# A change to a kernel

A Trainium2 kernel in raw Bass. Each change is traced through the code before it is run; then its result is given, and at the end why.

## The inputs

The reference program's inputs, by name, type and shape:

~~~text
L0_attn_x: float32 [16, 256, 128]
L0_attn_in_proj_w: float32 [512, 128]
L0_attn_conv_w: float32 [256, 1, 4]
L0_attn_conv_b: float32 [256]
L0_attn_x_proj_w: float32 [40, 256]
L0_attn_dt_proj_w: float32 [256, 8]
L0_attn_dt_proj_b: float32 [256]
L0_attn_A_log: float32 [256, 16]
L0_attn_D: float32 [256]
L0_attn_out_proj_w: float32 [128, 256]
L0_attn_ln1_g: float32 [128]
L0_attn_ln1_b: float32 [128]
L0_attn_ln2_g: float32 [128]
L0_attn_ln2_b: float32 [128]
L0_attn_ffn_w1: float32 [512, 128]
L0_attn_ffn_b1: float32 [512]
L0_attn_ffn_w2: float32 [128, 512]
L0_attn_ffn_b2: float32 [128]
L0_ffn_Wg: float32 [8, 128, 512]
L0_ffn_Wu: float32 [8, 128, 512]
L0_ffn_Wd: float32 [8, 512, 128]
~~~

## The kernel

This version passes the check below. Parts that the changes do not touch are left out, as marked.

~~~python
from contextlib import ExitStack
import concourse.bass as bass
from concourse import mybir
F32 = mybir.dt.float32
F32R = mybir.dt.float32r
ALU = mybir.AluOpType
ACT = mybir.ActivationFunctionType
P = 128
EPS = 1e-5
DMA = 16
PACK = {}
_at = 0
# ... lines 13 to 17 left out
def build(nc, x, packed, win, xproj, dtproj, wout, w1, w2, ffn_b2, wg, wu, wd, out):
    B, L, DM = x.shape
    NE, _, FF = wg.shape
    NS = 16
    TOK = 512
    NCH = B * L // TOK
    NJ = TOK // P
    NB = TOK // L
    DI = win.shape[1] // 2
    NT = DI // P
# ... lines 28 to 38 stand in the diff
    DT0 = 2 * BC
    XP = DT0 + DTR
    x_view = x.rearrange("(c b) (h p) d -> c p (b h) d", b=NB, p=P)
    out_view = out.rearrange("(c b) (h p) d -> c p (b h) d", b=NB, p=P)
    with ExitStack() as ctx:
        def sb(name, shape, dt=F32):
            return ctx.enter_context(nc.sbuf_tensor(name, shape, dt))
        def ps(name, shape):
            return ctx.enter_context(nc.psum_tensor(name, shape, F32))
        def sem(name):
            return ctx.enter_context(nc.semaphore(name))
        par = sb("par", [P, PACKED])
        a_neg = sb("a_neg", [P, NT, NS])
        win_sb = sb("win_sb", [P, 2 * DI])
        xproj_sb = sb("xproj_sb", [P, NT, XP])
        dtproj_sb = sb("dtproj_sb", [XP, DI])
        wout_sb = sb("wout_sb", [P, NT, DM])
        w1_sb = sb("w1_sb", [P, FFT * P])
        w2_sb = sb("w2_sb", [P, FFT, DM])
        b2_rows = sb("b2_rows", [P, DM])
        wg_hi = sb("wg_hi", [P, NE, FF], F32R)
        wg_lo = sb("wg_lo", [P, NE, FF], F32R)
# ... lines 61 to 74 stand in the diff
        bcdt = sb("bcdt", [XP, TOK])
# ... lines 76 to 81 stand in the diff
        dA = sb("dA", [P, DA_RING, NT, NB, L])
# ... lines 83 to 101 stand in the diff
        ve = sb("ve", [P, 4, NJ])
        rstd = sb("rstd", [P, 4, NJ])
        ps_g = ps("ps_g", [P, GU_RING, TOK])
        ps_u = ps("ps_u", [P, GU_RING, TOK])
        ps_y = ps("ps_y", [P, TOK])
        ps_b = ps("ps_b", [P, TOK])
        ps_c = ps("ps_c", [P, TOK])
        ps_m = ps("ps_m", [P, TOK])
        def col(name, k=0):
# ... lines 111 to 117 stand in the diff
        ln_var = [sem(f"ln_var{k}") for k in range(4)]
        ln_rstd = [sem(f"ln_rstd{k}") for k in range(4)]
        ln_done = [sem(f"ln_done{k}") for k in range(4)]
        aggr_held = sem("aggr_held")
        m_full, m_free = sem("m_full"), sem("m_free")
        xi_ready = sem("xi_ready")
        conv_taps = sem("conv_taps")
        xc_ready = sem("xc_ready")
        sp_abs = sem("sp_abs")
        sp_exps = sem("sp_exps")
        sp_logs = sem("sp_logs")
# ... lines 129 to 135 stand in the diff
        y_begun = sem("y_begun")
        y2_ready = sem("y2_ready")
        x1_ready = sem("x1_ready")
        x_hi_ready = sem("x_hi_ready")
        gu_full, silu_ready, hm_ready, down_done = (
            sem("gu_full"), sem("silu_ready"), sem("hm_ready"), sem("down_done"))
        yT_ready = sem("yT_ready")
        def wait(eng, s, value):
            if not (isinstance(value, int) and value <= 0):
# ... lines 145 to 155 stand in the diff
            before = sum(has(j, off) for j in range(-1, i) for _, _, off in M_USES)
            names = [n for _, n, off in M_USES if has(i, off)]
            return before + names.index(name) + 1
        ITER = list(range(-1, NCH + 2))
        def pipeline(eng, body):
            for i in ITER:
                if i < LOOP0 or i >= LOOP1:
                    body(i)
                elif i == LOOP0:
# ... lines 165 to 170 stand in the diff
            sp.dma_start(xf[:, :, :], x_view[0, :, :, :]).then_inc(xf_loaded, DMA)
            sp.dma_start(par[:, :], packed).then_inc(par_loaded, DMA)
            sp.dma_start(win_sb[:, :], win).then_inc(small_loaded, DMA)
            sp.dma_start(xproj_sb[:, :, :], xproj.rearrange("(k p) n -> p k n", p=P)).then_inc(small_loaded, DMA)
            sp.dma_start(dtproj_sb[DT0:XP, :], dtproj).then_inc(small_loaded, DMA)
            sp.dma_start(wout_sb[:, :, :], wout.rearrange("(k p) n -> p k n", p=P)).then_inc(small_loaded, DMA)
# ... lines 177 to 193 stand in the diff
                if has(i, -2):
                    sp.wait_ge(m_free, m_count(i, "turn4"))
                    sp.dma_start(out_view[bass.ds(i - 2, 1), :, :, :].rearrange("c p j d -> p (c j) d"), res[:, :, :]).then_inc(stored, DMA)
# ... lines 197 to 202 stand in the diff
            sp.wait_ge(stored, DMA * NCH)
        @block.tensor
        def _(pe):
            mm = nc.tensor.matmul
            def m_begin(i, name):
                wait(pe, m_free, m_count(i, name) - 1)
            def turn(dst, src):
# ... lines 210 to 224 stand in the diff
                r = k % GU_RING
                g = c * UNITS + k
                if k == 0:
                    wait(pe, m_free, m_count(c + 1, "turn3"))
                if isinstance(c, int) and c == 0 and f == 0 and e % 2 == 0:
                    pe.wait_ge(stage_lo, N_STAGE)
                wait(pe, hm_ready, g - GU_RING + 1)
                for bank, hi, lo in ((ps_g, wg_hi, wg_lo), (ps_u, wu_hi, wu_lo)):
                    cols = slice(f * P, (f + 1) * P)
                    mm(bank[:, r, :], hi[:, e, cols], x_hi[:, :], start=True, stop=False)
                    mm(bank[:, r, :], hi[:, e, cols], x_lo[:, :], start=False, stop=False)
                    last = mm(bank[:, r, :], lo[:, e, cols], x_hi[:, :], start=False, stop=True)
                last.then_inc(gu_full, 1)
            def down(c, k):
                e, f = divmod(k, FT)
                if k == 0:
                    wait(pe, yT_ready, c)
                    if isinstance(c, int) and c == 0:
                        pe.wait_ge(wd_loaded, DMA)
                    mm(ps_y[:, :], ident_r[:, :], x_hi[:, :], start=True, stop=False)
                    mm(ps_y[:, :], ident_r[:, :], x_lo[:, :], start=False, stop=False)
                wait(pe, hm_ready, c * UNITS + k + 1)
                mm(ps_y[:, :], wd_sb[:, e, f, :], hm[:, k % HM_RING, :], start=False,
                   stop=(k == UNITS - 1)).then_inc(down_done, 1)
            def misc(i, name):
                m_begin(i, name)
                if name in ("z0", "z1"):
                    t = int(name[1])
                    mm(ps_m[:, :], win_sb[:, DI + t * P:DI + (t + 1) * P], xnT[:, :],
                       start=True, stop=True).then_inc(m_full, 1)
                elif name in ("xi0", "xi1"):
                    if name == "xi0":
                        wait(pe, m_free, m_count(i, "turn1"))
                    t = int(name[2])
                    mm(ps_m[:, :], win_sb[:, t * P:(t + 1) * P], xnT[:, :],
                       start=True, stop=True).then_inc(m_full, 1)
                elif name == "turn1":
                    wait(pe, ln_done[0], i + 2)
                    turn(ps_m, xn1[:, :, :].rearrange("p j d -> p (j d)")).then_inc(m_full, 1)
                elif name == "x_proj":
                    wait(pe, xc_ready, 2 * (i + 2))
                    for t in range(NT):
                        last = mm(ps_m[0:XP, :], xproj_sb[:, t, :], xc[:, t, :], start=(t == 0), stop=(t == NT - 1))
                    last.then_inc(m_full, 1)
                elif name in ("dt0", "dt1"):
                    t = int(name[2])
                    wait(pe, m_free, m_count(i, "x_proj"))
                    mm(ps_m[:, :], dtproj_sb[DT0:XP, t * P:(t + 1) * P], bcdt[DT0:XP, :],
                       start=True, stop=True).then_inc(m_full, 1)
                elif name == "out_proj":
                    wait(pe, y2_ready, i)
                    for j in range(NJ):
                        for t in range(NT):
                            last = mm(ps_m[:, j * P:(j + 1) * P], y2[:, t, j * P:(j + 1) * P], wout_sb[:, t, :],
                                      start=(t == 0), stop=(t == NT - 1))
                    last.then_inc(m_full, 1)
                elif name in ("turn2", "turn3"):
                    k = int(name[4]) - 1
                    wait(pe, ln_done[k], i)
                    turn(ps_m, xn2[:, :, :].rearrange("p j d -> p (j d)")).then_inc(m_full, 1)
                elif name.startswith("ffn1_"):
                    t = int(name[5])
                    wait(pe, m_free, m_count(i, "turn2"))
                    mm(ps_m[:, :], w1_sb[:, t * P:(t + 1) * P], hT[:, :], start=True, stop=True).then_inc(m_full, 1)
                elif name == "ffn2":
                    wait(pe, m_free, m_count(i, "ffn1_3"))
                    for j in range(NJ):
                        for t in range(FFT):
                            last = mm(ps_m[:, j * P:(j + 1) * P], fh[:, t, j * P:(j + 1) * P], w2_sb[:, t, :],
                                      start=(t == 0), stop=(t == FFT - 1))
# ... lines 295 to 316 stand in the diff
        @block.scalar
        def _(act):
            fn = nc.scalar.activation
            def m_wait(i, name):
                act.wait_ge(m_full, m_count(i, name))
            def exps(c, n):
                g = c * NS + n
                wait(act, scanned, g - DA_RING + 1)
                for t in range(NT):
                    last = fn(dA[:, n % DA_RING, t, :, 1:L],
                              dt[:, t, :].rearrange("p (b l) -> p b l", b=NB)[:, :, 1:L],
                              ACT.Exp, scale=a_neg[:, t, n:n + 1])
                last.then_inc(dA_ready, 1)
            def burst(i, q):
                c, n0 = (i, (q + 1) * BURST) if q < 3 else (i + 1, 0)
                if q == 3:
# ... lines 333 to 341 stand in the diff
                g = c * UNITS + k
                act.wait_ge(gu_full, g + 1)
                wait(act, hm_ready, g - SG_RING + 1)
                fn(sg[:, k % SG_RING, :], ps_g[:, k % GU_RING, :], ACT.Silu).then_inc(silu_ready, 1)
            def copy_b(c, n):
                g = c * NS + n
                act.wait_ge(b_spread, g + 1)
                wait(act, w_ready, g - 1)
                fn(b_rep[:, n % 2, :], ps_b[:, :], ACT.Copy).then_inc(b_copied, 1)
            def begin_y(i):
                wait(act, y2_ready, i)
                for t in range(NT):
                    fn(y[:, t, :], xc[:, t, :], ACT.Copy, scale=col("D", t)).then_inc(y_begun, 1)
            def misc(i, name):
                m_wait(i, name)
                if name in ("z0", "z1"):
                    t = int(name[1])
                    wait(act, y2_ready, i)
                    fn(sz[:, t, :], ps_m[:, :], ACT.Silu).then_inc(m_free, 1)
                elif name == "turn1":
                    fn(xnT[:, :], ps_m[:, :], ACT.Identity, scale=col("g1"), bias=col("b1")).then_inc(m_free, 1)
                elif name in ("xi0", "xi1"):
                    t = int(name[2])
                    wait(act, sp_rest, 2 * (i + 1))
                    wait(act, u_ready, i + 1)
                    v = ps_m[:, :].rearrange("p (b l) -> p b l", b=NB)
                    fn(xi[:, t, :, TAPS - 1:], v, ACT.Copy).then_inc(xi_ready, 1)
                    fn(xc[:, t, :].rearrange("p (b l) -> p b l", b=NB), v, ACT.Copy,
                       scale=col("conv_w", TAPS * t + TAPS - 1)).then_inc(m_free, 1)
                elif name == "x_proj":
                    wait(act, bc_lo, i + 1)
                    fn(bcdt[:, :], ps_m[0:XP, :], ACT.Copy).then_inc(m_free, 1)
                elif name in ("dt0", "dt1"):
                    t = int(name[2])
                    if t == 0:
                        wait(act, dt_ready, i + 1)
                        if has(i, -1):
                            wait(act, m_full, m_count(i, "ffn2"))
                    fn(sp_exp[:, t, :], ps_m[:, :], ACT.Abs, bias=col("dt_b", t)).then_inc(sp_abs, 1)
                    fn(sp_relu[:, t, :], ps_m[:, :], ACT.Relu, bias=col("dt_b", t)).then_inc(m_free, 1)
                elif name == "turn2":
                    fn(hT[:, :], ps_m[:, :], ACT.Identity, scale=col("g2"), bias=col("b2")).then_inc(m_free, 1)
                elif name.startswith("ffn1_"):
                    t = int(name[5])
                    if t == 0 and has(i, 0):
                        wait(act, dt_ready, i + 1)
                    fn(fh[:, t, :], ps_m[:, :], ACT.Relu, bias=col("ffn_b1", t)).then_inc(m_free, 1)
# ... lines 389 to 439 stand in the diff
            def ln_stats(k, c, src):
                for j in range(NJ):
                    last = nc.vector.bn_stats(stats[:, k, j, :], src[:, j * P:(j + 1) * P])
                last.then_inc(ln_steps[k], 1)
                dve.wait_ge(ln_steps[k], 2 * c + 1)
                dve.sem_inc(aggr_held, 1)
                for j in range(NJ):
                    last = nc.vector.bn_aggr(mv[:, k, j, :], stats[:, k, j, :])
                last.then_inc(ln_steps[k], 1)
                dve.wait_ge(ln_steps[k], 2 * c + 2)
                ts(ve[:, k, :], mv[:, k, :, 1], EPS, None, ALU.add).then_inc(ln_var[k], 1)
            def ln_norm(k, c, dst, src):
                dve.wait_ge(ln_rstd[k], c + 1)
                for j in range(NJ):
# ... lines 454 to 459 stand in the diff
                g = i * NS + n
                dve.wait_ge(dA_ready, g + 1)
                dve.wait_ge(w_ready, g + 1)
                wait(dve, y_added, g)
# ... lines 464 to 469 stand in the diff
                dve.wait_ge(read_out, g + 1)
                if n == 0:
                    dve.wait_ge(y_begun, 2 * (i + 1))
                tt(y[:, :, :], y[:, :, :], h[:, :, :], ALU.add).then_inc(y_added, 1)
# ... lines 474 to 480 stand in the diff
                tt(flat(x1), flat(xb), ps_m[:, :], ALU.add).then_inc(m_free, 1)
                dve.wait_ge(m_free, m_count(i, "out_proj"))
                ln_stats(1, i - 1, flat(x1))
            def residual2(i):
                tt(flat(x1), flat(x1), flat(xb), ALU.add).then_inc(x1_ready, 1)
                dve.wait_ge(x1_ready, 3 * (i - 1) + 1)
                tt(x1[:, :, :], x1[:, :, :], b2_rows[:, :].unsqueeze(1).to_broadcast([P, NJ, DM]), ALU.add).then_inc(x1_ready, 2)
            def residual3(i):
                dve.wait_ge(x1_ready, 3 * i)
                dve.wait_ge(m_full, m_count(i, "ffn2"))
                tt(flat(x1), flat(x1), ps_m[:, :], ALU.add).then_inc(m_free, 1)
                dve.wait_ge(m_free, m_count(i, "ffn2"))
                ln_stats(2, i - 1, flat(x1))
            def conv(i, t):
                dve.wait_ge(m_free, m_count(i, f"xi{t}"))
                acc = xc[:, t, :].rearrange("p (b l) -> p b l", b=NB)
                for k in range(TAPS - 1):
                    if k:
                        dve.wait_ge(conv_taps, (TAPS - 1) * (2 * (i + 1) + t) + k)
                    stt(acc, xi[:, t, :, k:k + L], col("conv_w", TAPS * t + k), acc,
                        ALU.mult, ALU.add).then_inc(conv_taps, 1)
            def times(c, k):
                g = c * UNITS + k
                dve.wait_ge(silu_ready, g + 1)
                wait(dve, down_done, g - HM_RING + 1)
# ... lines 506 to 512 stand in the diff
            def body(i):
# ... lines 514 to 560 stand in the diff
            ts(a_neg[:, :, :], a_neg[:, :, :], -1.0, None, ALU.mult).then_inc(a_made, 1)
            pipeline(dve, body)
        @block.gpsimd
        def _(pool):
            tt = nc.gpsimd.tensor_tensor
            def rsqrt(k, c):
                pool.wait_ge(ln_var[k], c + 1)
                tt(rstd[:, k, :], ve[:, k, :], minus_half[:, :], ALU.pow).then_inc(ln_rstd[k], 1)
            def dbx(c, n):
                g = c * NS + n
                pool.wait_ge(b_copied, g + 1)
                wait(pool, scanned, g - W_RING + 1)
                if n == 0:
# ... lines 574 to 629 stand in the diff
           L0_ffn_Wg, L0_ffn_Wu, L0_ffn_Wd):
    import numpy as np
    import concourse.bacc as bacc
    from concourse.bass_utils import run_bass_kernel_spmd
    def channels(a, tail=1):
        a = np.asarray(a).reshape(-1, P, tail)
# ... lines 636 to 645 left out
    arrays = {
# ... lines 647 to 655 left out
        "wg": np.asarray(L0_ffn_Wg), "wu": np.asarray(L0_ffn_Wu), "wd": np.asarray(L0_ffn_Wd),
# ... lines 657 to 665 left out
~~~

## The check

Each version is built for the chip and then run in the instruction-level simulator with its race detector on. The run must end, and the outputs must be finite and agree with the reference within bounds. A version can fail by a data race, a semaphore race, a deadlock, NaN or inf, wrong values, a read of memory that it has not written, or a refusal by the build. The simulator fills memory that was never written with NaN and refuses most reads of bytes that still belong to an earlier tile.

## Change 1, to the kernel above

~~~diff
--- before.py
+++ after.py
@@ -28,11 +28,12 @@
     TAPS = 4
     FT = FF // P
     UNITS = NE * FT
-    HALF = UNITS // 2
     FFT = w1.shape[1] // P
     SLOTS = UNITS
-    DA_RING, W_RING, GU_RING, SG_RING, HM_RING = 8, 2, 2, 2, 4
+    SWITCH = 20
+    DA_RING, W_RING, GU_RING, SG_RING, HM_RING = 8, 2, 2, 2, 8
     BURST = 4
+    BURST_AT = (4, 12, 20, 28)
     assert SLOTS == 2 * NS and DM == P and DA_RING == 2 * BURST
     BC = 2 * NS
     DTR = dtproj.shape[0]
@@ -61,14 +62,16 @@
         wu_hi = sb("wu_hi", [P, NE, FF], F32R)
         wu_lo = sb("wu_lo", [P, NE, FF], F32R)
         wd_sb = sb("wd_sb", [P, NE, FT, DM])
-        w_stage = sb("w_stage", [P, 2, FF])
         ident = sb("ident", [P, P])
         ident_r = sb("ident_r", [P, P], F32R)
         pick = sb("pick", [2 * BC, BC])
         pick_r = sb("pick_r", [2 * BC, BC], F32R)
         minus_half = sb("minus_half", [P, NJ])
+        one = sb("one", [P, 1])
         xf = sb("xf", [P, NJ, DM])
-        xn1 = sb("xn1", [P, NJ, DM])
+        xn1_hT = sb("xn1_hT", [P, TOK])
+        xn1 = xn1_hT[:, :].rearrange("p (j d) -> p j d", d=DM)
+        hT = xn1_hT
         xnT = sb("xnT", [P, TOK])
         xi = sb("xi", [P, NT, NB, L + TAPS - 1])
         xc = sb("xc", [P, NT, TOK])
@@ -76,6 +79,7 @@
         sp_relu = sb("sp_relu", [P, NT, TOK])
         sz = sb("sz", [P, NT, TOK])
         bc = sb("bc", [2 * BC, TOK], F32R)
+        bc_late = sb("bc_late", [2 * BC, TOK], F32R)
         dt = sb("dt", [P, NT, TOK])
         u = sb("u", [P, NT, TOK])
         b_rep = sb("b_rep", [P, 2, TOK])
@@ -83,19 +87,19 @@
         w = sb("w", [P, W_RING, NT, TOK])
         h = sb("h", [P, NT, TOK])
         y = sb("y", [P, NT, TOK])
-        y2 = sb("y2", [P, NT, TOK])
         xb = sb("xb", [P, NJ, DM])
         x1 = sb("x1", [P, NJ, DM])
         xn2 = sb("xn2", [P, NJ, DM])
-        hT = sb("hT", [P, TOK])
         fh = sb("fh", [P, FFT, TOK])
         sp_exp = fh[:, 0:NT, :]
         sp_log = fh[:, NT:2 * NT, :]
+        y2 = fh[:, 0:NT, :]
         x_hi = sb("x_hi", [P, TOK], F32R)
         x_lo = sb("x_lo", [P, TOK], F32R)
         sg = sb("sg", [P, SG_RING, TOK])
         hm = sb("hm", [P, HM_RING, TOK])
-        yT = sb("yT", [P, TOK])
+        yT = xn2[:, :, :].rearrange("p j d -> p (j d)")
+        w_stage = hm[:, :, :].rearrange("p (r e) f -> p r e f", e=2)
         res = sb("res", [P, NJ, DM])
         stats = sb("stats", [P, 4, NJ, 6])
         mv = sb("mv", [P, 4, NJ, 2])
@@ -111,7 +115,7 @@
             return par[:, PACK[name][0] + k:PACK[name][0] + k + 1]
         par_loaded, small_loaded, wd_loaded = sem("par_loaded"), sem("small_loaded"), sem("wd_loaded")
         stage_loaded, stage_hi, stage_lo = sem("stage_loaded"), sem("stage_hi"), sem("stage_lo")
-        ident_steps, consts_made, a_exp, a_made = sem("ident_steps"), sem("consts_made"), sem("a_exp"), sem("a_made")
+        ident_steps, consts_made, halves_made, a_exp, a_made = sem("ident_steps"), sem("consts_made"), sem("halves_made"), sem("a_exp"), sem("a_made")
         ring_zeroed, pads_zeroed = sem("ring_zeroed"), sem("pads_zeroed")
         xf_loaded, xb_loaded, stored = sem("xf_loaded"), sem("xb_loaded"), sem("stored")
         ln_steps = [sem(f"ln_steps{k}") for k in range(4)]
@@ -129,7 +133,7 @@
         sp_rest = sem("sp_rest")
         sp_round = sem("sp_round")
         dt_ready, u_ready = sem("dt_ready"), sem("u_ready")
-        bc_hi, bc_lo = sem("bc_hi"), sem("bc_lo")
+        bc_hi, bc_lo, bc_kept = sem("bc_hi"), sem("bc_lo"), sem("bc_kept")
         b_spread, c_spread, b_copied = sem("b_spread"), sem("c_spread"), sem("b_copied")
         dA_ready, w_ready = sem("dA_ready"), sem("w_ready")
         scanned, read_out, y_added = sem("scanned"), sem("read_out"), sem("y_added")
@@ -145,11 +149,11 @@
                 eng.wait_ge(s, value)
         def has(i, off):
             return not isinstance(i, int) or 0 <= i + off < NCH
-        M_USES = [(0, "z0", 0), (1, "z1", 0), (2, "out_proj", -1), (3, "turn1", 1), (4, "xi0", 1),
-                  (5, "turn2", -1), (6, "ffn1_0", -1), (7, "ffn1_1", -1), (8, "ffn1_2", -1),
-                  (9, "ffn1_3", -1), (10, "xi1", 1), (11, "ffn2", -1), (13, "x_proj", 1),
-                  (14, "turn3", -1), (16, "dt0", 1), (17, "dt1", 1), (20, "turn4", -2)]
-        LOOP0, LOOP1 = 2, NCH - 1
+        M_USES = [(0, "z0", 0), (1, "z1", 0), (2, "turn1", 1), (3, "out_proj", -1), (4, "xi0", 1),
+                  (7, "xi1", 1), (8, "turn2", -1), (9, "ffn1_0", -1), (10, "ffn1_1", -1), (11, "ffn1_2", -1),
+                  (12, "ffn1_3", -1), (15, "ffn2", -1), (16, "x_proj", 1), (17, "dt0", 1), (18, "dt1", 1),
+                  (19, "turn3", -1), (24, "turn4", -2)]
+        LOOP0, LOOP1 = 2, NCH - 2
         def m_count(i, name):
             if not isinstance(i, int):
                 return m_count(LOOP0, name) + (i - LOOP0) * len(M_USES)
@@ -165,6 +169,15 @@
                     with eng.Fori(LOOP0, LOOP1) as r:
                         body(r)
         N_STAGE = 2 * NE // 2
+        STAGE_RING = HM_RING // 2
+        def stage_piece(i, k):
+            at = {(0, 3 * p + 1): p for p in range(N_STAGE)}
+            return at.get((i, k)) if isinstance(i, int) else None
+        def unit_at(k):
+            return (-2, UNITS - SWITCH + k) if k < SWITCH else (-1, k - SWITCH)
+        def down_slot(j):
+            burst = min(b for b in BURST_AT + (BURST_AT[0] + SLOTS,) if b > j)
+            return burst + 2 if burst - j <= 3 else burst if burst - j <= 5 else j + 6
         block = ctx.enter_context(nc.Block())
         @block.sync
         def _(sp):
@@ -177,17 +190,20 @@
             sp.dma_start(w1_sb[:, :], w1).then_inc(small_loaded, DMA)
             sp.dma_start(w2_sb[:, :, :], w2.rearrange("(k p) n -> p k n", p=P)).then_inc(small_loaded, DMA)
             sp.dma_start(b2_rows[:, :], ffn_b2).then_inc(small_loaded, DMA)
-            for s in range(N_STAGE):
+            def load_piece(s):
                 src = (wg, wu)[s // (NE // 2)]
                 e = 2 * (s % (NE // 2))
-                wait(sp, stage_lo, s)
-                sp.dma_start(w_stage[:, :, :], src[e:e + 2, :, :].rearrange("e p f -> p e f")).then_inc(stage_loaded, DMA)
-                if s == 1:
-                    sp.dma_start(wd_sb[:, :, :, :], wd.rearrange("e (k p) d -> p e k d", p=P)).then_inc(wd_loaded, DMA)
+                wait(sp, stage_lo, s - STAGE_RING + 1)
+                sp.dma_start(w_stage[:, s % STAGE_RING, :, :], src[e:e + 2, :, :].rearrange("e p f -> p e f")).then_inc(stage_loaded, DMA)
+            for s in range(STAGE_RING):
+                load_piece(s)
+            sp.wait_ge(ln_done[0], 1)
+            sp.dma_start(xf[:, :, :], x_view[1, :, :, :]).then_inc(xf_loaded, DMA)
+            sp.dma_start(wd_sb[:, :, :, :], wd.rearrange("e (k p) d -> p e k d", p=P)).then_inc(wd_loaded, DMA)
             def body(i):
-                if has(i, 2):
-                    wait(sp, ln_done[0], i + 2)
-                    sp.dma_start(xf[:, :, :], x_view[bass.ds(i + 2, 1), :, :, :].rearrange("c p j d -> p (c j) d")).then_inc(xf_loaded, DMA)
+                if has(i, 3):
+                    wait(sp, ln_done[0], i + 3)
+                    sp.dma_start(xf[:, :, :], x_view[bass.ds(i + 3, 1), :, :, :].rearrange("c p j d -> p (c j) d")).then_inc(xf_loaded, DMA)
                 if has(i, -1):
                     wait(sp, x1_ready, 3 * (i - 1))
                     sp.dma_start(xb[:, :, :], x_view[bass.ds(i - 1, 1), :, :, :].rearrange("c p j d -> p (c j) d")).then_inc(xb_loaded, DMA)
@@ -197,6 +213,9 @@
             for i in ITER:
                 if i < LOOP0 or i >= LOOP1 - 1:
                     body(i)
+                    if i == -1:
+                        for s in range(STAGE_RING, N_STAGE):
+                            load_piece(s)
                 elif i == LOOP0:
                     with sp.Fori(LOOP0, LOOP1 - 1) as r:
                         body(r)
@@ -210,15 +229,17 @@
                 for j in range(NJ):
                     last = nc.tensor.transpose(dst[:, j * P:(j + 1) * P], src[:, j * P:(j + 1) * P], ident[:, :])
                 return last
-            def spread(c, n):
-                g = c * NS + n
+            def spread_b(c, n):
                 if n == 0:
                     wait(pe, bc_lo, c + 1)
-                wait(pe, b_copied, g)
+                wait(pe, b_copied, c * NS + n)
                 mm(ps_b[:, :], pick_r[:, n:n + 1].to_broadcast([2 * BC, P]), bc[:, :],
                    start=True, stop=True).then_inc(b_spread, 1)
-                wait(pe, read_out, g)
-                mm(ps_c[:, :], pick_r[:, NS + n:NS + n + 1].to_broadcast([2 * BC, P]), bc[:, :],
+            def spread_c(c, n):
+                if n == 0:
+                    wait(pe, bc_kept, c + 1)
+                wait(pe, read_out, c * NS + n)
+                mm(ps_c[:, :], pick_r[:, NS + n:NS + n + 1].to_broadcast([2 * BC, P]), bc_late[:, :],
                    start=True, stop=True).then_inc(c_spread, 1)
             def up(c, k):
                 e, f = divmod(k, FT)
@@ -295,22 +316,26 @@
                     last.then_inc(m_full, 1)
                 elif name == "turn4":
                     wait(pe, yT_ready, i - 1)
-                    turn(ps_m, yT[:, :]).then_inc(m_full, 1)
+                    turn(ps_m, yT).then_inc(m_full, 1)
             def body(i):
                 for k in range(SLOTS):
-                    uo, uk = (-2, HALF + k) if k < HALF else (-1, k - HALF)
-                    if has(i, uo):
-                        up(i + uo, uk)
-                    if k % 2 == 1 and k < SLOTS - 1 and has(i, 0):
-                        spread(i, (k + 1) // 2)
-                    if k == SLOTS - 1 and has(i, 1):
-                        spread(i + 1, 0)
+                    if k % 2 == 0:
+                        c, n = (0, k // 2 + 1) if k < SLOTS - 2 else (1, 0)
+                        if has(i, c):
+                            spread_b(i + c, n)
+                    elif has(i, 0):
+                        spread_c(i, k // 2)
+                    for j in range(k - SLOTS, k):
+                        if j + SLOTS > 0 and (down_slot(j) if j >= 0 else down_slot(j + SLOTS) - SLOTS) == k:
+                            off, unit = unit_at(j) if j >= 0 else (-2, j + SLOTS - SWITCH)
+                            if has(i, off):
+                                down(i + off, unit)
+                    off, unit = unit_at(k)
+                    if has(i, off):
+                        up(i + off, unit)
                     for slot, name, off in M_USES:
                         if slot == k and has(i, off):
                             misc(i, name)
-                    do, dk = (-2, HALF + k - 2) if k < HALF + 2 else (-1, k - HALF - 2)
-                    if has(i, do):
-                        down(i + do, dk)
             pe.wait_ge(consts_made, 3)
             pe.wait_ge(small_loaded, 7 * DMA)
             pipeline(pe, body)
@@ -333,9 +358,10 @@
                     wait(act, dt_ready, i + 2)
                 for n in range(n0, n0 + BURST):
                     exps(c, n)
-            def softplus_logs(i):
+            def softplus_exp(i):
                 act.wait_ge(sp_abs, 2 * (i + 2))
                 fn(sp_exp, sp_exp, ACT.Exp, scale=-1.0).then_inc(sp_exps, 1)
+            def softplus_log(i):
                 act.wait_ge(sp_exps, i + 2)
                 fn(sp_log, sp_exp, ACT.Ln, bias=1.0).then_inc(sp_logs, 1)
             def silu(c, k):
@@ -389,51 +415,50 @@
                 elif name == "turn3":
                     wait(act, gu_full, UNITS * (i - 1))
                     fn(x_hi[:, :], ps_m[:, :], ACT.Copy).then_inc(x_hi_ready, 1)
+            def split_hi(s):
+                dst = (wg_hi, wu_hi)[s // (NE // 2)]
+                e = 2 * (s % (NE // 2))
+                act.wait_ge(stage_loaded, DMA * (s + 1))
+                fn(dst[:, e:e + 2, :], w_stage[:, s % STAGE_RING, :, :], ACT.Copy).then_inc(stage_hi, 1)
             def conv_silu(i, t):
                 act.wait_ge(conv_taps, (TAPS - 1) * (2 * (i + 1) + t + 1))
                 fn(xc[:, t, :], xc[:, t, :], ACT.Silu, bias=col("conv_b", t)).then_inc(xc_ready, 1)
             def body(i):
                 for k in range(SLOTS):
+                    if k % 2 == 0:
+                        c, n = (0, k // 2 + 1) if k < SLOTS - 2 else (1, 0)
+                        if has(i, c):
+                            copy_b(i + c, n)
                     if k == 1 and has(i, 0):
                         begin_y(i)
-                    q, at = divmod(k, 8)
-                    if at == 3 and has(i, 0 if q < 3 else 1):
-                        burst(i, q)
-                    if k == 19 and has(i, 1):
-                        softplus_logs(i)
-                    if k == HALF + 2 and has(i, -2):
+                    if k in BURST_AT:
+                        q = BURST_AT.index(k)
+                        if has(i, 0 if q < 3 else 1):
+                            burst(i, q)
+                        if q == 2 and has(i, 1):
+                            softplus_exp(i)
+                    if k == 23 and has(i, -2):
                         act.wait_ge(down_done, UNITS * (i - 1))
-                        fn(yT[:, :], ps_y[:, :], ACT.Copy).then_inc(yT_ready, 1)
-                    uo, uk = (-2, HALF + k) if k < HALF else (-1, k - HALF)
-                    if has(i, uo):
-                        silu(i + uo, uk)
-                    if k % 2 == 1 and k < SLOTS - 1 and has(i, 0):
-                        copy_b(i, (k + 1) // 2)
-                    if k == SLOTS - 1 and has(i, 1):
-                        copy_b(i + 1, 0)
+                        fn(yT, ps_y[:, :], ACT.Copy).then_inc(yT_ready, 1)
+                    off, unit = unit_at(k)
+                    if has(i, off):
+                        silu(i + off, unit)
                     for slot, name, off in M_USES:
                         if slot == k and has(i, off) and name not in ("out_proj", "ffn2", "turn4"):
                             misc(i, name)
-                    if k in (5, 12) and has(i, 1):
-                        conv_silu(i, 0 if k == 5 else 1)
+                    if k in (9, 11) and has(i, 1):
+                        conv_silu(i, 0 if k == 9 else 1)
+                    if k == 24 and has(i, 1):
+                        softplus_log(i)
+                    if stage_piece(i, k) is not None:
+                        split_hi(stage_piece(i, k))
             act.wait_ge(par_loaded, DMA)
             lo, hi = PACK["A_log"]
             fn(a_neg[:, :, :].rearrange("p t n -> p (t n)"), par[:, lo:hi], ACT.Exp).then_inc(a_exp, 1)
             act.wait_ge(a_made, 1)
             act.wait_ge(ring_zeroed, 1)
             act.wait_ge(pads_zeroed, 1)
-            body(-1)
-            for s in range(N_STAGE):
-                dst = (wg_hi, wu_hi)[s // (NE // 2)]
-                e = 2 * (s % (NE // 2))
-                act.wait_ge(stage_loaded, DMA * (s + 1))
-                fn(dst[:, e:e + 2, :], w_stage[:, :, :], ACT.Copy).then_inc(stage_hi, 1)
-            for i in ITER[1:]:
-                if i < LOOP0 or i >= LOOP1:
-                    body(i)
-                elif i == LOOP0:
-                    with act.Fori(LOOP0, LOOP1) as r:
-                        body(r)
+            pipeline(act, body)
         @block.vector
         def _(dve):
             tt, ts, stt = nc.vector.tensor_tensor, nc.vector.tensor_scalar, nc.vector.scalar_tensor_tensor
@@ -454,6 +479,8 @@
                     last = ts(dst[:, j, :], src[:, j * P:(j + 1) * P], mv[:, k, j, 0:1], rstd[:, k, j:j + 1],
                               ALU.subtract, ALU.mult)
                 return last
+            def norm1(c):
+                ln_norm(0, c, xn1, flat(xf)).then_inc(ln_done[0], 1)
             def flat(tile):
                 return tile[:, :, :].rearrange("p j d -> p (j d)")
             def scan(i, n):
@@ -464,6 +491,8 @@
                 nc.vector.tensor_tensor_scan(
                     flat(h), dA[:, n % DA_RING, :, :, :].rearrange("p t b l -> p (t b l)"),
                     w[:, n % W_RING, :, :].rearrange("p t l -> p (t l)"), 0.0, ALU.mult, ALU.add).then_inc(scanned, 1)
+            def read(i, n):
+                g = i * NS + n
                 dve.wait_ge(scanned, g + 1)
                 dve.wait_ge(c_spread, g + 1)
                 tt(h[:, :, :], h[:, :, :], ps_c[:, :].unsqueeze(1).to_broadcast([P, NT, TOK]), ALU.mult).then_inc(read_out, 1)
@@ -474,7 +503,9 @@
             def gate(i):
                 dve.wait_ge(y_added, NS * i)
                 dve.wait_ge(m_free, m_count(i - 1, "z1"))
-                tt(y2[:, :, :], y[:, :, :], sz[:, :, :], ALU.mult).then_inc(y2_ready, 1)
+                if has(i, 0):
+                    dve.wait_ge(dt_ready, i + 1)
+                tt(y2, y[:, :, :], sz[:, :, :], ALU.mult).then_inc(y2_ready, 1)
             def residual1(i):
                 dve.wait_ge(xb_loaded, DMA * i)
                 dve.wait_ge(m_full, m_count(i, "out_proj"))
@@ -506,7 +537,8 @@
                 tt(hm[:, k % HM_RING, :], sg[:, k % SG_RING, :], ps_u[:, k % GU_RING, :], ALU.mult).then_inc(hm_ready, 1)
             def split_bc(i):
                 dve.wait_ge(m_free, m_count(i, "x_proj"))
-                wait(dve, c_spread, NS * (i + 1))
+                wait(dve, b_spread, NS * (i + 1))
+                wait(dve, bc_kept, i + 1)
                 nc.vector.tensor_copy(bc[:, :], bcdt[0:2 * BC, :]).then_inc(bc_hi, 1)
                 dve.wait_ge(bc_hi, i + 2)
                 tt(bc[BC:2 * BC, :], bcdt[BC:2 * BC, :], bc[BC:2 * BC, :].bitcast(F32), ALU.subtract).then_inc(bc_lo, 1)
@@ -514,47 +546,51 @@
                 for k in range(SLOTS):
                     if k == 0 and has(i, -1):
                         gate(i)
-                    if k == 1 and has(i, 1):
-                        dve.wait_ge(xf_loaded, DMA * (i + 2))
-                        ln_stats(0, i + 1, flat(xf))
-                    if k == 2 and has(i, 1):
-                        if has(i, 0):
-                            dve.wait_ge(m_full, m_count(i - 1, "turn1"))
-                        ln_norm(0, i + 1, xn1, flat(xf)).then_inc(ln_done[0], 1)
+                    off, unit = unit_at(k)
+                    if has(i, off):
+                        times(i + off, unit)
+                    if k == 19 and has(i, -1):
+                        dve.wait_ge(x_hi_ready, i)
+                        tt(x_lo[:, :], ps_m[:, :], x_hi[:, :].bitcast(F32), ALU.subtract).then_inc(m_free, 1)
+                    if has(i, 0):
+                        (scan if k % 2 == 0 else read)(i, k // 2)
                     if k == 3 and has(i, -1):
                         residual1(i)
-                    if k == 4 and has(i, -1):
+                    if k == 6 and has(i, -1):
                         ln_norm(1, i - 1, xn2, flat(x1)).then_inc(ln_done[1], 1)
-                    if k == 5 and has(i, 1):
+                    if k == 7 and has(i, 1):
                         conv(i, 0)
-                    if k == 7 and has(i, -1):
-                        residual2(i)
-                    if k == 11 and has(i, 1):
+                    if k == 9 and has(i, 1):
                         conv(i, 1)
                     if k == 12 and has(i, -1):
+                        residual2(i)
+                    if k == 15 and has(i, -1):
                         residual3(i)
-                    if k == 13 and has(i, -1):
+                    if k == 17 and has(i, -1):
                         ln_norm(2, i - 1, xn2, flat(x1)).then_inc(ln_done[2], 1)
-                    if k == 15 and has(i, -1):
-                        dve.wait_ge(x_hi_ready, i)
-                        tt(x_lo[:, :], ps_m[:, :], x_hi[:, :].bitcast(F32), ALU.subtract).then_inc(m_free, 1)
-                    if k == 20 and has(i, 1):
+                    if k == 22 and has(i, 1):
                         dve.wait_ge(sp_exps, i + 2)
                         ts(xi[:, :, :, TAPS - 1:], sp_exp.rearrange("p t (b l) -> p t b l", b=NB), 1.0, -1.0,
                            ALU.add, ALU.add).then_inc(sp_round, 1)
-                    if k == 22 and has(i, -2):
+                    if k == 24 and has(i, -2):
                         dve.wait_ge(m_full, m_count(i, "turn4"))
                         ln_stats(3, i - 2, ps_m[:, :])
-                    if k == 23 and has(i, -2):
+                    if k == 26 and has(i, -2):
                         wait(dve, stored, DMA * (i - 2))
                         ln_norm(3, i - 2, res, ps_m[:, :]).then_inc(m_free, 1)
-                    if k == SLOTS - 2 and has(i, 1):
+                    if k == 26 and has(i, 2):
+                        dve.wait_ge(xf_loaded, DMA * (i + 3))
+                        ln_stats(0, i + 2, flat(xf))
+                    if k == 28 and has(i, 1):
                         split_bc(i)
-                    if k % 2 == 0 and has(i, 0):
-                        scan(i, k // 2)
-                    uo, uk = (-2, HALF + k) if k < HALF else (-1, k - HALF)
-                    if has(i, uo):
-                        times(i + uo, uk)
+                    if k == 30 and has(i, 2):
+                        dve.wait_ge(m_full, m_count(i, "turn1"))
+                        if has(i, -1):
+                            dve.wait_ge(m_full, m_count(i, "ffn1_3"))
+                        norm1(i + 2)
+            dve.wait_ge(xf_loaded, DMA)
+            ln_stats(0, 0, flat(xf))
+            norm1(0)
             nc.vector.memset(dA[:, :, :, :, 0:1], 0.0).then_inc(ring_zeroed, 1)
             nc.vector.memset(xi[:, :, :, 0:TAPS - 1], 0.0).then_inc(pads_zeroed, 1)
             dve.wait_ge(a_exp, 1)
@@ -574,56 +610,68 @@
                     pool.wait_ge(u_ready, c + 1)
                 tt(w[:, n % W_RING, :, :], u[:, :, :], b_rep[:, n % 2, :].unsqueeze(1).to_broadcast([P, NT, TOK]),
                    ALU.mult).then_inc(w_ready, 1)
-            def softplus_sum(i):
+            def softplus_sum(i, part):
                 e = sp_exp.rearrange("p t (b l) -> p t b l", b=NB)
-                pool.wait_ge(sp_round, i + 2)
-                pool.wait_ge(sp_logs, i + 2)
-                tt(e, e, xi[:, :, :, TAPS - 1:], ALU.subtract).then_inc(sp_rest, 1)
-                pool.wait_ge(sp_rest, 2 * (i + 1) + 1)
-                tt(sp_log, sp_log, sp_exp, ALU.add).then_inc(sp_rest, 1)
-                pool.wait_ge(sp_rest, 2 * (i + 2))
-                pool.wait_ge(m_free, m_count(i, "dt1"))
-                wait(pool, dA_ready, NS * (i + 1))
-                tt(dt[:, :, :], sp_relu[:, :, :], sp_log, ALU.add).then_inc(dt_ready, 1)
+                if part == 0:
+                    pool.wait_ge(sp_round, i + 2)
+                    pool.wait_ge(sp_logs, i + 2)
+                    tt(e, e, xi[:, :, :, TAPS - 1:], ALU.subtract).then_inc(sp_rest, 1)
+                elif part == 1:
+                    pool.wait_ge(sp_rest, 2 * (i + 1) + 1)
+                    tt(sp_log, sp_log, sp_exp, ALU.add).then_inc(sp_rest, 1)
+                else:
+                    pool.wait_ge(sp_rest, 2 * (i + 2))
+                    pool.wait_ge(m_free, m_count(i, "dt1"))
+                    wait(pool, dA_ready, NS * (i + 1))
+                    tt(dt[:, :, :], sp_relu[:, :, :], sp_log, ALU.add).then_inc(dt_ready, 1)
+            def scale_xc(i):
+                pool.wait_ge(dt_ready, i + 2)
+                wait(pool, w_ready, NS * (i + 1))
+                tt(u[:, :, :], dt[:, :, :], xc[:, :, :], ALU.mult).then_inc(u_ready, 1)
+            def keep_bc(i):
+                pool.wait_ge(bc_lo, i + 2)
+                wait(pool, c_spread, NS * (i + 1))
+                tt(bc_late[:, :], bc[:, :].bitcast(F32), one[0:2 * BC, :].to_broadcast([2 * BC, TOK]), ALU.mult).then_inc(bc_kept, 1)
+            def split_lo(s):
+                hi, lo = ((wg_hi, wg_lo), (wu_hi, wu_lo))[s // (NE // 2)]
+                e = 2 * (s % (NE // 2))
+                pool.wait_ge(stage_hi, s + 1)
+                tt(lo[:, e:e + 2, :], w_stage[:, s % STAGE_RING, :, :], hi[:, e:e + 2, :].bitcast(F32),
+                   ALU.subtract).then_inc(stage_lo, 1)
             def body(i):
                 for k in range(SLOTS):
-                    for ln, slot, off in ((0, 1, 1), (1, 3, -1), (2, 12, -1), (3, 22, -2)):
+                    if k % 2 == 0 and k < SLOTS - 2 and has(i, 0):
+                        dbx(i, k // 2 + 1)
+                    if k == SLOTS - 2 and has(i, 1):
+                        dbx(i + 1, 0)
+                    for ln, slot, off in ((1, 4, -1), (2, 16, -1), (3, 25, -2), (0, 28, 2)):
                         if k == slot and has(i, off):
                             rsqrt(ln, i + off)
-                    if k % 2 == 1 and k < SLOTS - 1 and has(i, 0):
-                        dbx(i, (k + 1) // 2)
-                    if k == 20 and has(i, 1):
-                        softplus_sum(i)
+                    if k in (24, 25, 26) and has(i, 1):
+                        softplus_sum(i, k - 24)
+                    if k == SLOTS - 3 and has(i, 1):
+                        scale_xc(i)
                     if k == SLOTS - 1 and has(i, 1):
-                        pool.wait_ge(dt_ready, i + 2)
-                        wait(pool, w_ready, NS * (i + 1))
-                        tt(u[:, :, :], dt[:, :, :], xc[:, :, :], ALU.mult).then_inc(u_ready, 1)
-                        dbx(i + 1, 0)
-            nc.gpsimd.memset(minus_half[:, :], -0.5).then_inc(ident_steps, 1)
+                        keep_bc(i)
+                    if stage_piece(i, k) is not None:
+                        split_lo(stage_piece(i, k))
+            nc.gpsimd.memset(minus_half[:, :], -0.5).then_inc(halves_made, 1)
+            nc.gpsimd.memset(one[:, :], 1.0).then_inc(halves_made, 1)
             nc.gpsimd.memset(ident[:, :], 0.0).then_inc(ident_steps, 1)
             nc.gpsimd.memset(pick[:, :], 0.0).then_inc(ident_steps, 1)
-            pool.wait_ge(ident_steps, 3)
+            pool.wait_ge(ident_steps, 2)
             nc.gpsimd.affine_select(out=ident[:, :], in_=ident[:, :], compare_op=ALU.not_equal, fill=1.0,
                                     base=0, pattern=[[-1, P]], channel_multiplier=1).then_inc(consts_made, 1)
             for part in range(2):
                 nc.gpsimd.affine_select(out=pick[:, :], in_=pick[:, :], compare_op=ALU.not_equal, fill=1.0,
                                         base=-part * BC, pattern=[[-1, BC]], channel_multiplier=1).then_inc(ident_steps, 1)
-                pool.wait_ge(ident_steps, 4 + part)
+                pool.wait_ge(ident_steps, 3 + part)
             pool.wait_ge(consts_made, 1)
+            pool.wait_ge(halves_made, 2)
+            rsqrt(0, 0)
             nc.gpsimd.tensor_copy(ident_r[:, :], ident[:, :]).then_inc(consts_made, 1)
             nc.gpsimd.tensor_copy(pick_r[:, :], pick[:, :]).then_inc(consts_made, 1)
-            body(-1)
-            for s in range(N_STAGE):
-                hi, lo = ((wg_hi, wg_lo), (wu_hi, wu_lo))[s // (NE // 2)]
-                e = 2 * (s % (NE // 2))
-                pool.wait_ge(stage_hi, s + 1)
-                tt(lo[:, e:e + 2, :], w_stage[:, :, :], hi[:, e:e + 2, :].bitcast(F32), ALU.subtract).then_inc(stage_lo, 1)
-            for i in ITER[1:]:
-                if i < LOOP0 or i >= LOOP1:
-                    body(i)
-                elif i == LOOP0:
-                    with pool.Fori(LOOP0, LOOP1) as r:
-                        body(r)
+            pipeline(pool, body)
 def kernel(L0_attn_x, L0_attn_in_proj_w, L0_attn_conv_w, L0_attn_conv_b, L0_attn_x_proj_w, L0_attn_dt_proj_w,
            L0_attn_dt_proj_b, L0_attn_A_log, L0_attn_D, L0_attn_out_proj_w, L0_attn_ln1_g, L0_attn_ln1_b,
            L0_attn_ln2_g, L0_attn_ln2_b, L0_attn_ffn_w1, L0_attn_ffn_b1, L0_attn_ffn_w2, L0_attn_ffn_b2,
~~~

### Trace

1. The hunks, in order.
- Constants: HALF gives way to SWITCH=20, HM_RING goes 4→8, and BURST_AT=(4,12,20,28).
- Buffers: xn1 and hT share xn1_hT, y2 is fh[:,0:NT], yT is xn2, and w_stage is hm seen as [P,4,2,512]. New are `one` and bc_late.
- Semaphores: halves_made and bc_kept are new.
- M_USES is reordered and LOOP1 becomes NCH-2. Helpers stage_piece, unit_at and down_slot are added.
- SP: load_piece on a ring of 4, and xf prefetched three chunks ahead.
- PE: spread is split in two, and downs follow down_slot.
- ACT: softplus is split, and split_hi moves into iteration 0.
- DVE: scan and read alternate, norm1 moves to slot 30, and the residual2, residual3 and conv slots move.
- Pool: softplus in three parts, scale_xc, keep_bc, split_lo, and new constant counts.

2. Shapes. SLOTS = UNITS = 32 is asserted. The printed src is [2,P,FF] against w_stage[P,2,TOK], which needs FF=512, hence FT=4, NE=8 and N_STAGE=8. The last piece stands at slot 3*7+1=22, inside 32 slots. These fit together.

3. Does down_slot lose or reorder a unit? Slots 0,1,2,3 go to 4,6,6,6. Slots 4..8 go to 10,11,12,12,12. Slots 9..11 go to 14, and 12..16 to 18,19,20,20,20. Slots 17..19 go to 22. Slots 20..24 go to 26,27,28,28,28, and 25..27 to 30. Slots 28..31 go to 34,35,36,36, which is 2,3,4,4 of the next trip. For j=-1 the unit is 11 of chunk i-2, followed by j=0, unit 12. All are in order, and the delay is at most 6. `times` asks for down_done g-7, so eight hm slots suffice.

4. w_stage over hm. The first hm write is times(0,0), in trip 1 slot 20. It waits silu_ready, which follows gu_full, and up(0,0) first has `pe.wait_ge(stage_lo, N_STAGE)`. All eight pieces have been consumed by then, so the alias closes.

5. yT over xn2. ACT writes yT at slot 23, after waiting m_full for turn3 at slot 19, whose matmuls read xn2. PE reads yT in turn4, and DVE waits m_full for turn4 at slot 24 before writing xn2 at slot 6 of the next trip. The slot 17 write follows residual3, which waits for ffn2, later than turn2. Closed.

6. xn1 over hT. norm1 at slot 30 waits m_full for turn1(i) and for ffn1_3(i), the last reader of hT. ACT writes hT after m_full of turn2, which PE issues after turn1. Closed by those waits.

7. Loop counts. In gate, m_count(i-1,"z1") at symbolic i=2 gives the value for 2 less 17, while trip 1 has 16 uses, so it is one too small. DVE has already waited in trip 1 for m_free of x_proj in split_bc, which is later than z1, so the short value does no harm.

8. Constants. The ident and pick memsets give ident_steps 2, and the two affine_selects give 3 and 4, matching `3 + part`. rsqrt(0,0) waits halves_made 2 and ln_var[0]; DVE reaches that increment with only xf_loaded and its own steps before it. Startup moves.

9. stage_loaded. SP issues pieces 0 to 3 with waits of stage_lo -3..0, which are no waits at all. ACT then takes piece 0 at `act.wait_ge(stage_loaded, DMA * (s + 1))`, value 16, on a semaphore that four DMAs add to with no wait between them. The Trainium skill's DMA page says that with two DMAs in flight on one semaphore, a count of 16·(k+1) can be filled by the later one's engines. The old code held one piece in flight. Whether the detector treats transfers issued on one queue as ordered is not shown, so this is a possible semaphore race in trip 0.

10. SP order against DVE. norm1(c) raises ln_done[0] to c+1. norm1(0) runs before the loop (1), body(-1) slot 30 runs norm1(1) (2), body(0) slot 30 runs norm1(2) (3), and body(1) slot 30 runs norm1(3) (4). SP runs `wait(sp, ln_done[0], i + 3)` first in body(i), then the xf load, and only then `if has(i, -1):` with the xb load.

11. Does SP pass in the early trips?
- body(-1) waits for 2, met at DVE trip -1 slot 30. Slot 26 there needs xf_loaded 32, from the loads of chunks 0 and 1. It passes.
- Pieces 4..7 wait stage_lo 1..4, met at Pool trip 0 slots 1,4,7,10.
- body(0) waits for 3, met at DVE trip 0 slot 30. No xb is wanted there. It passes.

12. Trip 1 on SP. has(1,3) holds for NCH of at least 5, so SP waits for ln_done[0] ≥ 4. The sole source of the fourth increment is norm1(3), DVE trip 1 slot 30. The xb load of chunk 0 stands behind that wait on the same SP stream.

13. Trip 1 on DVE. At slot 3, has(1,-1) holds and residual1(1) begins with `dve.wait_ge(xb_loaded, DMA * i)`, value 16. No xb load has been issued: body(-1) and body(0) fail has(i,-1), and the startup lines load only xf among the two. DVE cannot leave slot 3, hence cannot reach slot 30. SP waits for DVE and DVE waits for SP.

14. Does another line break the cycle? ln_done[0] is incremented only inside norm1, and xb_loaded only by that one SP load. The whole SP body lies in the diff and the printed lines. Before the change SP waited for ln_done[0] i+2, raised at slot 2, just ahead of residual1 at slot 3, so that version ran through. Now the increment lies 27 slots behind the point that needs xb.

15. `NCH = B * L // TOK` is 16 * 256 // 512 = 8 for the printed input shape. A run-time loop over range(2, NCH-2) has a trip only from NCH=5, and there the cycle closes on every schedule. At NCH=4, has(1,3) would be false and trip 1 would pass.

16. Remaining places. y2 over sp_exp: gate waits dt_ready i+1, after the earlier softplus has read it, and ACT's dt0 waits m_full of ffn2, later than out_proj, the reader of y2. bc_late: keep_bc waits bc_lo and c_spread, and split_bc waits bc_kept and b_spread. Both close.

17. Weighing. The shared stage_loaded count may be flagged earlier, in trip 0, but depends on how the detector orders one queue's transfers. The SP and DVE cycle in trip 1 follows from printed waits alone, given at least five chunks. The forecast is a hang at residual1 of trip 1, with a semaphore race as the alternative.

Verdict before the run: it deadlocks (chance of passing: 6 in 100).

### Result

The version failed with a semaphore race.

~~~text
SemaphoreRace: Activation (I-2619) waits for semaphore $103 stage_loaded >= 80, which can be met by SP (I-71) (incremented it to 80) and also by SP (I-77) (incremented it to 128): on hardware the wait may pass after either.
~~~

## Trying a fix

Step 9 found the shared `stage_loaded` count; the message shows it in the second round, 80 being the wait for piece 4 and 128 the load of piece 7. Each ring slot needs its own semaphore. Steps 12 and 13 found the xb cycle, so xb must be loaded before xf.

~~~diff
--- before.py
+++ after.py
@@ -115,5 +115,6 @@
             return par[:, PACK[name][0] + k:PACK[name][0] + k + 1]
         par_loaded, small_loaded, wd_loaded = sem("par_loaded"), sem("small_loaded"), sem("wd_loaded")
-        stage_loaded, stage_hi, stage_lo = sem("stage_loaded"), sem("stage_hi"), sem("stage_lo")
+        stage_loaded = [sem(f"stage_loaded{k}") for k in range(HM_RING // 2)]
+        stage_hi, stage_lo = sem("stage_hi"), sem("stage_lo")
         ident_steps, consts_made, halves_made, a_exp, a_made = sem("ident_steps"), sem("consts_made"), sem("halves_made"), sem("a_exp"), sem("a_made")
         ring_zeroed, pads_zeroed = sem("ring_zeroed"), sem("pads_zeroed")
@@ -195,5 +196,5 @@
                 e = 2 * (s % (NE // 2))
                 wait(sp, stage_lo, s - STAGE_RING + 1)
-                sp.dma_start(w_stage[:, s % STAGE_RING, :, :], src[e:e + 2, :, :].rearrange("e p f -> p e f")).then_inc(stage_loaded, DMA)
+                sp.dma_start(w_stage[:, s % STAGE_RING, :, :], src[e:e + 2, :, :].rearrange("e p f -> p e f")).then_inc(stage_loaded[s % STAGE_RING], DMA)
             for s in range(STAGE_RING):
                 load_piece(s)
@@ -202,10 +203,10 @@
             sp.dma_start(wd_sb[:, :, :, :], wd.rearrange("e (k p) d -> p e k d", p=P)).then_inc(wd_loaded, DMA)
             def body(i):
+                if has(i, -1):
+                    wait(sp, x1_ready, 3 * (i - 1))
+                    sp.dma_start(xb[:, :, :], x_view[bass.ds(i - 1, 1), :, :, :].rearrange("c p j d -> p (c j) d")).then_inc(xb_loaded, DMA)
                 if has(i, 3):
                     wait(sp, ln_done[0], i + 3)
                     sp.dma_start(xf[:, :, :], x_view[bass.ds(i + 3, 1), :, :, :].rearrange("c p j d -> p (c j) d")).then_inc(xf_loaded, DMA)
-                if has(i, -1):
-                    wait(sp, x1_ready, 3 * (i - 1))
-                    sp.dma_start(xb[:, :, :], x_view[bass.ds(i - 1, 1), :, :, :].rearrange("c p j d -> p (c j) d")).then_inc(xb_loaded, DMA)
                 if has(i, -2):
                     sp.wait_ge(m_free, m_count(i, "turn4"))
@@ -419,5 +420,5 @@
                 dst = (wg_hi, wu_hi)[s // (NE // 2)]
                 e = 2 * (s % (NE // 2))
-                act.wait_ge(stage_loaded, DMA * (s + 1))
+                act.wait_ge(stage_loaded[s % STAGE_RING], DMA * (s // STAGE_RING + 1))
                 fn(dst[:, e:e + 2, :], w_stage[:, s % STAGE_RING, :, :], ACT.Copy).then_inc(stage_hi, 1)
             def conv_silu(i, t):
~~~

Piece s+4 is issued only after `stage_lo` reaches s+1, hence after the ACT wait for piece s on the same slot's semaphore, so each count has one source. The xb load now waits only for the previous trip's `x1_ready`, which frees residual1. Three semaphores are added. The main risk is another fault in the steady loop or the last trips, which the early stop hid; the printed waits show none. Chance of passing: 66 in 100.

The patched version passed the check.

The run confirms that the patched version passes, though it was not run on a chip. The semaphores cure the race and keep four pieces in flight. The xb swap also went in, but no run tested it alone. The forecast's "waits only for the previous trip's `x1_ready`" is false: the previous body's `wait(sp, ln_done[0], i + 3)` also stands ahead on SP. The store still sits behind the xf wait; by the printed waits the xf block could follow it.

## Why change 1 failed

The deciding rule is on the Trainium skill's DMA page: each engine adds its own +1, so a later load's early engines can fill the count while part of the earlier one has not landed. One issuing queue does not prevent it. The page reports stale data on trn2 from this pattern, so on the chip `split_hi` could copy stale bytes into the weights. Before the change `wait(sp, stage_lo, s)` kept one piece in flight.

The trace in hindsight. Step 9 found the shared count and the page's rule, then stopped at "Whether the detector treats transfers issued on one queue as ordered is not shown". The page it cites says that one queue gives no completion order. It examined piece 0; the message names the second group, whose overlap could be had from the placement 3p+1: Pool frees piece 3 at slot 10, and ACT waits for piece 4 at slot 13. Step 17 called the race merely possible and ranked a trip 1 hang above this trip 0 fault.

The hang in steps 12 and 13 agrees with the printed waits for NCH of at least 5, but no run showed it: the race was reported first. The patched version does not have it, because its `if has(i, 3):` block comes after the xb load, so `residual1` gets its data before SP waits for `norm1`.

To carry over. When a staging buffer grows from one piece to a ring, check whether several DMAs can now add to one completion semaphore before the consumer's wait; if they can, and the later ones are not issued only after the earlier ones have landed, a threshold below their total no longer identifies a landed piece, even from one issuing queue. A wait for the total of all of them stays sound.
